# A change to a kernel

A Trainium2 kernel in raw Bass. Each change is traced through the code before it is run; then its result is given, and at the end why.

## The inputs

The reference program's inputs, by name, type and shape:

~~~text
L0_attn_a_x: float32 [16, 256, 256]
L0_attn_a_Wq: float32 [256, 256]
L0_attn_a_Wk: float32 [256, 256]
L0_attn_a_Wv: float32 [256, 256]
L0_attn_a_Wo: float32 [256, 256]
L0_attn_b_Wq: float32 [16, 256]
L0_attn_b_Wk: float32 [16, 256]
L0_attn_b_Wog: float32 [256, 256]
L0_attn_b_Wig: float32 [256, 256]
L0_attn_b_g_weight: float32 [256]
L0_ffn_gate_cp: float32 [2033]
L0_ffn_up_cp: float32 [2033]
L0_ffn_down_cp: float32 [2033]
~~~

## The kernel

This version passes the check below. Parts that the changes do not touch are left out, as marked.

~~~python
from contextlib import ExitStack
import numpy as np
import concourse.bass as bass
from concourse import mybir
ACT = mybir.ActivationFunctionType
ALU = mybir.AluOpType
AX = mybir.AxisListType
F32 = mybir.dt.float32
F32R = mybir.dt.float32r
BF16 = mybir.dt.bfloat16
P = 128
B = 16
S = 256
D = 256
NT = B * S // P
TB = S // P
CT = D // P
H = 16
DK = D // H
HH = 8
NP = H // 2
EPS = 1e-5
NEG = -3.0e38
INTER = 1024
MT = INTER // P
N_CTRL = 2033
WIN = 6
FRONT = 2
BACK = 3
N_CP = FRONT + N_CTRL + BACK
KG = 16
NG = 7
GR = NG * KG
# ... lines 34 to 43 stand in the diff
    n = INTER * D
    t = np.linspace(0.0, N_CTRL - 1.0, n, dtype=np.float64)
    i = np.clip(np.floor(t).astype(np.int64), 0, N_CTRL - 2)
    f = (t - i).astype(np.float32).astype(np.float64)
    coef = [
        0.5 * (-f + 2 * f * f - f * f * f),
        0.5 * (2 - 5 * f * f + 3 * f * f * f),
        0.5 * (f + 4 * f * f - 3 * f * f * f),
        0.5 * (-f * f + f * f * f),
    ]
    rows = np.arange(n) // D
    base = 127 * (rows // 64) + 2 * (rows % 64) - FRONT
    phi = np.zeros((n, WIN))
    for k in range(4):
        m = np.clip(i + k - 1, 0, N_CTRL - 1) - base
        assert m.min() >= 0 and m.max() < WIN
        np.add.at(phi, (np.arange(n), m), coef[k])
    phi = phi.reshape(MT, P, D, WIN).transpose(0, 1, 3, 2)
    return np.ascontiguousarray(phi.reshape(MT, P, WIN * D).astype(np.float32))
def decay_windows():
    w = np.zeros((GR, 6, S), np.float32)
    run, start, krun, kstart, qwin, kwin = (w[:, n] for n in range(6))
    for g in range(4):
        r = slice(KG * g, KG * g + KG)
# ... lines 68 to 72 left out
    for g, ref, length in ((4, 64, 64), (5, 192, 64), (6, 128, 128)):
        r = slice(KG * g, KG * g + KG)
# ... lines 75 to 81 left out
def build(nc, x, a_wq, a_wk, a_wv, a_wo, b_wq, b_wk, b_wog, b_wig, g_weight, cps, phi, windows, out):
    outer = ExitStack()
    with outer:
        def sb(name, shape, dt, where=outer):
            return where.enter_context(nc.sbuf_tensor(name, shape, dt))
        sems = {}
        def sem(name):
            sems[name] = outer.enter_context(nc.semaphore(name))
            return sems[name]
        bank = [outer.enter_context(nc.psum_tensor(f"bank{n}", [P, 512], F32)) for n in range(4)]
        pair_a = outer.enter_context(nc.psum_tensor("pair_a", [P, 2, 512], F32))
        pair_b = outer.enter_context(nc.psum_tensor("pair_b", [P, 2, 512], F32))
        bank_t, bank_p, bank_o, bank_y = bank
        prep_bank = bank + [pair_a[:, 0], pair_a[:, 1], pair_b[:, 0], pair_b[:, 1]]
# ... lines 96 to 103 left out
        wqk_hi = sb("wqk_hi", [P, 2, CT, GR], F32R)
        wqk_lo = sb("wqk_lo", [P, 2, CT, GR], F32R)
        st = sb("st", [P, 2, TB, 6], F32)
        mv = sb("mv", [P, 2, TB, 2], F32)
        ve = sb("ve", [P, 2, TB], F32)
        rs = sb("rs", [P, 2, TB], F32)
        negm = sb("negm", [P, 2, TB], F32)
        nmr = sb("nmr", [P, 2, TB], F32)
        quarter = sb("quarter", [P, 1], F32)
        spline = sb("spline", [P, 3 * MT, D], F32)
        wnat = spline[:, 0:6 * CT, :].rearrange("p (w o) c -> p w o c", w=6)
        bnat = spline[0:KG, 6 * CT:6 * CT + 2, :]
        with ExitStack() as at:
            wq, wk, wv, wo = ((sb(n + "_hi", [P, CT, D], F32R, at), sb(n + "_lo", [P, CT, D], F32R, at))
                              for n in ("wq", "wk", "wv", "wo"))
            cpw = sb("cpw", [P, 3, MT, WIN], F32, at)
            basis = sb("basis", [P, 2, WIN, P], F32, at)
            prod = sb("prod", [P, WIN, P], F32, at)
            xn = sb("xn", [P, TB, D], F32, at)
# ... lines 123 to 131 stand in the diff
            oT = sb("oT", [P, 2, 2, S], F32, at)
            rden = sb("rden", [P, 2, TB, HH], F32, at)
            att = sb("att", [P, TB, D], F32, at)
            attT_hi = sb("attT_hi", [P, CT, S], F32R, at)
            attT_lo = sb("attT_lo", [P, CT, S], F32R, at)
        with ExitStack() as ft:
            wg_hi = sb("wg_hi", [P, CT, INTER], F32R, ft)
            wg_lo = sb("wg_lo", [P, CT, INTER], F32R, ft)
            wu_hi = sb("wu_hi", [P, CT, INTER], F32R, ft)
            wu_lo = sb("wu_lo", [P, CT, INTER], F32R, ft)
            wd_hi = sb("wd_hi", [P, MT, D], F32R, ft)
            wd_lo = sb("wd_lo", [P, MT, D], F32R, ft)
            xn_f = sb("xn_f", [P, 2 * TB, D], F32, ft)
            fT_hi = sb("fT_hi", [P, 2, CT, 2 * S], F32R, ft)
            fT_lo = sb("fT_lo", [P, 2, CT, 2 * S], F32R, ft)
            gact = sb("gact", [P, 2, 2 * S], F32, ft)
            inter = sb("inter", [P, 2, 2 * S], F32, ft)
            in_hi = sb("in_hi", [P, 2, 2 * S], F32R, ft)
            in_lo = sb("in_lo", [P, 2, 2 * S], F32R, ft)
# ... lines 151 to 159 left out
            am_hi = sb("am_hi", [P, TB, S], F32R, ft)
            am_lo = sb("am_lo", [P, TB, S], F32R, ft)
            junk = sb("junk", [P, D], F32, ft)
            ssq = sb("ssq", [P, TB], F32, ft)
            vs = sb("vs", [P, TB], F32, ft)
            rr = sb("rr", [P, TB], F32, ft)
        row = iter(range(3 * MT))
        def gwork(n, parts=P):
            r = next(row)
            for _ in range(n - 1):
                next(row)
            return spline[0:parts, r:r + n, :]
        gx0, gx1, am, rms, gact_o = (gwork(2) for _ in range(5))
        gx = (gx0, gx1)
        qk = gwork(2, GR)
        qs, kt, ks, dt, dec, qwn, kwn, dq, dk, fq, fk = (gwork(1, GR)[:, 0] for _ in range(11))
        heads = nc.dram_tensor("heads", [2, 2, 4, HH, DK, S], F32, kind="Internal").ap()
        s_x = [sem(f"x_loaded{n}") for n in range(4)]
        s_w = sem("weights_loaded")
# ... lines 179 to 185 stand in the diff
        per = {}
        def counted(name, n):
            s = sem(name)
            per[s.name] = n
            return s
        a_bn, a_mv, a_ve = counted("a_bn", 2), counted("a_mv", 2), counted("a_ve", 1)
        a_xn = counted("a_xn", 2)
        a_xl = counted("a_xl", 1)
        a_qkl = counted("a_qkl", 2)
        a_mx = counted("a_mx", NP)
        a_m = counted("a_m", 4)
        a_mh, a_ml = counted("a_mh", 2), counted("a_ml", 2)
        a_rd, a_at = counted("a_rd", 2), counted("a_at", 2)
        a_atl = counted("a_atl", 1)
        a_res = counted("a_res", 1)
        by_dve = [a_bn, a_mv, a_ve, a_xn, a_xl, a_qkl, a_mx, a_m, a_mh, a_ml, a_rd, a_at, a_atl, a_res]
        a_rs, a_pm = counted("a_rs", 1), counted("a_pm", NP)
        a_sp4 = counted("a_spl", 9)
        by_pool = [a_rs, a_pm, a_sp4]
        a_xh, a_qkh = counted("a_xh", 1), counted("a_qkh", 2)
        a_v, a_e = counted("a_v", 1), counted("a_e", NP)
        a_o, a_ath = counted("a_o", 2), counted("a_ath", 1)
        a_pr = counted("a_pr", 3)
        by_act = [a_pr, a_xh, a_qkh, a_v, a_e, a_o, a_ath]
        a_xT, a_qkp, a_vp = counted("a_xT", 1), counted("a_qkp", 2), counted("a_vp", 1)
# ... lines 211 to 220 stand in the diff
        s_out = sem("out_stored")
        def ffn_semaphores(tag):
            f = Signals()
            def own(n, count):
                return counted(f"{tag}_{n}", count)
            f.bn, f.mv, f.ve, f.xn, f.xl = own("bn", 4), own("mv", 4), own("ve", 1), own("xn", 4), own("xl", 2)
            f.up, f.il, f.res = own("up", MT), own("il", MT), own("res", 2)
            f.dve = [f.bn, f.mv, f.ve, f.xn, f.xl, f.up, f.il, f.res]
            f.rs = own("rs", 1)
            f.pool = [f.rs]
            f.xh, f.si, f.ih = own("xh", 2), own("si", MT), own("ih", MT)
            f.act = [f.xh, f.si, f.ih]
            f.xT, f.gp, f.upp, f.dp = own("xT", 2), own("gp", MT), own("upp", MT), own("dp", MT)
            f.pe = [f.xT, f.gp, f.upp, f.dp]
            return f
        f1, f2 = ffn_semaphores("f1"), ffn_semaphores("f2")
        def gla_semaphores():
            f = Signals()
            def own(n, count=1):
                return counted(f"g_{n}", count)
# ... lines 241 to 258 left out
        def upto(s, b, k):
            return per[s.name] * (b + LEAD) + k
        def mm3(pe, dst, l_hi, l_lo, r_hi, r_lo, first, last):
            pe.matmul(dst, l_hi, r_hi, start=first, stop=False)
            pe.matmul(dst, l_hi, r_lo, start=False, stop=False)
            return pe.matmul(dst, l_lo, r_hi, start=False, stop=last)
# ... lines 265 to 267 left out
        bank_y4 = bank_y[:, :].rearrange("p (t h w) -> p t h w", t=TB, h=HH)
# ... lines 269 to 304 left out
        def _(sp):
            sp.dma_start(X[:, 0:TB, :], x_t[:, 0:TB, :]).then_inc(s_x[0], 16)
            for n, w in enumerate((a_wq, a_wk, a_wv, a_wo, b_wog, b_wig)):
                sp.dma_start(wnat[:, n], w.rearrange("(o p) c -> p o c", p=P)).then_inc(s_w, 16)
            for n, w in enumerate((b_wq, b_wk)):
                sp.dma_start(bnat[:, n, :], w).then_inc(s_w, 16)
            sp.dma_start(X[:, TB:2 * TB, :], x_t[:, TB:2 * TB, :]).then_inc(s_x[1], 16)
            sp.dma_start(basis[:, 0], phi_t[0, :, :, 0:P]).then_inc(a_phi, 16)
            for w in range(3):
                for half in range(2):
                    window = bass.AP(tensor=cps.tensor, offset=w * N_CP + 127 * half,
                                     ap=[[2, 64], [254, MT], [1, WIN]])
                    sp.dma_start(cpw[64 * half:64 * half + 64, w], window).then_inc(s_cp, 16)
            sp.dma_start(X[:, 2 * TB:4 * TB, :], x_t[:, 2 * TB:4 * TB, :]).then_inc(s_x[2], 16)
            lead(sp, a_stk + a_md + a_wr + [a_phi])
            def stack_half(b, u, h, after_use=True):
                sp.wait_ge(a_qkh, upto(a_qkh, b, h + 1))
                sp.sem_inc(passed_sp, 1)
                sp.wait_ge(a_qkl, upto(a_qkl, b, h + 1))
                sp.sem_inc(passed_sp, 1)
                if after_use:
                    sp.wait_ge(a_stp, upto(a_stp, b - 2, 4 * h + 4))
# ... lines 327 to 349 stand in the diff
            sp.dma_start(X[:, 4 * TB:, :], x_t[:, 4 * TB:, :]).then_inc(s_x[3], 16)
            def period(b, j, u, prev=True, nxt=True, nxt2=True, nxt3=True):
                max_rows(b, u, 1)
                if nxt:
                    sp.wait_ge(a_sp4, upto(a_sp4, b - 1, 9))
                    sp.sem_inc(passed_sp, 1)
                    tile = j + u
                    sp.dma_start(basis[:, 1 - u], phi_t[bass.ds(tile, 1), :, :, (1 - u) * P:(1 - u) * P + P]
                                 .rearrange("j p m c -> (j p) m c")).then_inc(a_phi, 16)
                if nxt2:
                    stack_half(b + 2, u, 0)
                if nxt:
                    max_rows(b + 1, 1 - u, 0)
                if nxt2:
                    stack_half(b + 2, u, 1)
            run_periods(sp, period)
            sp.wait_ge(s_fturn, 1)
            sp.dma_start(gw_row[:, :], g_weight.rearrange("(o c) -> o c", o=1).to_broadcast([P, D])
                         ).then_inc(s_gload, 16)
            sp.dma_start(win[:, :, :], windows).then_inc(s_gload, 16)
            with sp.Fori(0, PAIRS) as g:
                sp.wait_ge(f2.res, upto(f2.res, g, 2))
                sp.dma_start(out_t[:, bass.ds(2 * TB * g, 2 * TB), :],
                             X[:, bass.ds(2 * TB * g, 2 * TB), :]).then_inc(s_out, 16)
            sp.wait_ge(s_out, 16 * PAIRS)
        @block.gpsimd
        def _(pool):
# ... lines 377 to 384 left out
            pool.memset(V[:, :, :, :, DK:DK + 1], 1.0).then_inc(s_const, 1)
            pool.memset(V[:, :, :, :, DK + 1:32], 0.0).then_inc(s_const, 1)
# ... lines 387 to 390 left out
            pool.wait_ge(s_ident, 2)
            pool.tensor_copy(ident16[:, :], ident[:, :]).then_inc(s_const, 1)
            def rstd(b, u):
                pool.wait_ge(a_ve, upto(a_ve, b, 1))
                pool.tensor_tensor(rs[:, u, :], ve[:, u, :], half_neg[:, 0, :], ALU.pow).then_inc(a_rs, 1)
            def mask(b, p):
                pool.wait_ge(a_e, upto(a_e, b, p + 1))
                pool.sem_inc(passed_pool, 1)
                diag = prob[:, p % 2, :, 0:2 * P].rearrange("p h (t q) -> p h t q", t=2)
                pool.affine_select(out=diag, in_=diag, compare_op=ALU.is_ge, fill=0.0, base=0,
                                   pattern=[[0, 2], [0, 2], [1, P]], channel_multiplier=-1).then_inc(a_pm, 1)
            def spline_rows(b, j, u, w):
                steps = 3 * w
                pool.wait_ge(a_pr, upto(a_pr, b, w + 1))
                pool.tensor_tensor(prod[:, 0:3], prod[:, 0:3], prod[:, 3:6], ALU.add).then_inc(a_sp4, 1)
                pool.wait_ge(a_sp4, upto(a_sp4, b, steps + 1))
                pool.tensor_tensor(prod[:, 0], prod[:, 0], prod[:, 1], ALU.add).then_inc(a_sp4, 1)
                pool.wait_ge(a_sp4, upto(a_sp4, b, steps + 2))
# ... lines 409 to 425 stand in the diff
                for p in range(NP):
                    mask(b, p)
                    if p == 4 and nxt3:
                        rstd(b + 3, 1 - u)
                    if p in (2, 4, 7):
                        spline_rows(b, j, u, p // 3)
            run_periods(pool, period)
            def ffn(f):
                def rstd4(g):
                    pool.wait_ge(f.ve, upto(f.ve, g, 1))
                    pool.tensor_tensor(rs[:, :, :], ve[:, :, :], half_neg[:, :, :], ALU.pow).then_inc(f.rs, 1)
                def run():
                    with pool.Fori(1, PAIRS) as g:
                        rstd4(g)
                return rstd4, run
            def g_rstd(n, u):
                pool.wait_ge(g_.ve, upto(g_.ve, n, 1))
                pool.tensor_tensor(rs[:, u, :], ve[:, u, :], half_neg[:, 0, :], ALU.pow).then_inc(g_.rs, 1)
# ... lines 444 to 514 left out
        def _(pe):
# ... lines 516 to 518 left out
            for n in range(6):
                dst = prep_bank[n][:, :].rearrange("p (c o) -> p c o", c=CT)
                for o in range(CT):
                    for c in range(CT):
                        t = pe.transpose(dst[:, c, P * o:P * o + P], wnat[:, n, o, P * c:P * c + P], ident[:, :])
# ... lines 524 to 534 left out
                        i = pe.transpose(bank_t[:, S * c + P * t:S * c + P * t + P], xn[:, t, P * c:P * c + P], ident[:, :])
                i.then_inc(a_xT, 1)
            def proj_qk(b, u, h):
                for n, w in enumerate((wq, wk)):
                    for c in range(CT):
                        cols = slice(P * h, P * h + P)
                        i = mm3(pe, bank_p[:, S * n:S * n + S], w[0][:, c, cols], w[1][:, c, cols],
                                xT_hi[:, u, c, :], xT_lo[:, u, c, :], c == 0, c == CT - 1)
                i.then_inc(a_qkp, 1)
            def proj_v(b, u):
                for t in range(TB):
                    for c in range(CT):
                        tok = slice(P * t, P * t + P)
                        i = mm3(pe, bank_y[:, D * t:D * t + D], xT_hi[:, u, c, tok], xT_lo[:, u, c, tok],
                                wv[0][:, c, :], wv[1][:, c, :], c == 0, c == CT - 1)
                i.then_inc(a_vp, 1)
            def scores(b, u, p, both=False):
                h = p // 4
                if p % 4 == 0:
# ... lines 554 to 564 stand in the diff
            def turn_max(b, h):
                pe.wait_ge(a_m, upto(a_m, b, 2 * h + 2))
                for t in range(TB):
                    i = pe.transpose(bank_t[0:HH, P * t:P * t + P], mx2[:, h, t, :], ident[:, :])
                i.then_inc(a_mT, 1)
# ... lines 570 to 582 stand in the diff
                if p == 0:
                    pe.wait_ge(a_v, upto(a_v, b, 1))
                if p % 4 == 0:
                    pe.wait_ge(a_o, upto(a_o, b, p // 4))
                g = (p % 4) // 2
                for n in range(2):
                    at = 32 * ((2 * p + n) % 4)
                    pe.matmul(bank_o[at:at + 32, S * g:S * g + S], V[:, u, 0, 2 * p + n, :],
                              prob[:, p % 2, n, P:3 * P], start=True, stop=False, tile_position=(0, at))
                for n in range(2):
                    at = 32 * ((2 * p + n) % 4)
                    i = pe.matmul(bank_o[at:at + 32, S * g + P:S * g + S], V[:, u, 1, 2 * p + n, :],
                                  prob[:, p % 2, n, 0:P], start=False, stop=True, tile_position=(0, at))
                i.then_inc(a_pv, 1)
            def turn_o(b, h):
                pe.wait_ge(a_o, upto(a_o, b, h + 1))
                for t in range(TB):
                    for g in range(2):
                        i = pe.transpose(bank_y[:, S * t + P * g:S * t + P * g + P], oT[:, h, g, P * t:P * t + P],
# ... lines 602 to 609 left out
            def proj_out(b):
                pe.wait_ge(a_atl, upto(a_atl, b, 1))
                for t in range(TB):
                    for c in range(CT):
                        tok = slice(P * t, P * t + P)
                        i = mm3(pe, bank_p[:, D * t:D * t + D], attT_hi[:, c, tok], attT_lo[:, c, tok],
                                wo[0][:, c, :], wo[1][:, c, :], c == 0, c == CT - 1)
                i.then_inc(a_y, 1)
            for b in range(2):
                if b:
                    pe.wait_ge(a_xl, upto(a_xl, b - 1, 1))
                turn_x(b, b)
                pe.wait_ge(a_xl, upto(a_xl, b, 1))
                if b:
                    pe.wait_ge(a_qkl, upto(a_qkl, b - 1, 2))
                proj_qk(b, b, 0)
                pe.wait_ge(a_qkl, upto(a_qkl, b, 1))
                if b == 0:
                    proj_qk(b, b, 1)
                else:
# ... lines 630 to 640 stand in the diff
            pe.wait_ge(a_mx, upto(a_mx, 0, NP))
# ... lines 642 to 647 stand in the diff
                        pe.wait_ge(a_ml, upto(a_ml, b, 1))
                        turn_x(b + 2, u)
                    if p == 1:
                        if nxt2:
                            pe.wait_ge(a_xl, upto(a_xl, b + 2, 1))
                        else:
                            pe.wait_ge(a_ml, upto(a_ml, b, 1))
                        turn_max(b, 1)
                    if p == 2 and prev:
                        pe.wait_ge(a_at, upto(a_at, b - 1, 1))
                        turn_o(b - 1, 1)
                    if p == 3:
                        if prev:
                            pe.wait_ge(a_ml, upto(a_ml, b, 2))
                            turn_att(b - 1)
                        if nxt2:
                            pe.wait_ge(a_xl, upto(a_xl, b + 2, 1))
                            pe.wait_ge(a_res, upto(a_res, b - 2, 1))
                            pe.wait_ge(a_qkl, upto(a_qkl, b + 1, 2))
# ... lines 667 to 669 left out
                        if not prev:
                            pe.wait_ge(a_v, upto(a_v, 0, 1))
                        proj_v(b + 1, 1 - u)
                    if p == 5:
                        if nxt2:
                            pe.wait_ge(a_qkl, upto(a_qkl, b + 2, 1))
                            proj_qk(b + 2, u, 1)
                        if nxt:
                            pe.wait_ge(a_ml, upto(a_ml, b, 2))
                            pe.wait_ge(a_atl, upto(a_atl, b - 1, 1))
                            turn_max(b + 1, 0)
                    if p == 6:
                        if nxt:
                            pe.wait_ge(a_v, upto(a_v, b + 1, 1))
                        else:
                            pe.wait_ge(a_at, upto(a_at, b - 1, 2))
                        turn_o(b, 0)
                    if p == 7 and prev:
                        if nxt2:
# ... lines 689 to 696 stand in the diff
            turn_o(B - 1, 1)
            turn_att(B - 1)
            pe.wait_ge(a_res, upto(a_res, B - 2, 1))
            proj_out(B - 1)
            def turn_spline(fills):
                for n in fills:
                    if n >= 8:
                        pe.wait_ge(s_flo, n - 7)
                    for c in range(CT):
                        for r in range(2):
                            i = pe.transpose(fill_bank[n % 8][:, 2 * P * c + P * r:2 * P * c + P * r + P],
                                             spline[:, 2 * n + r, P * c:P * c + P], ident[:, :])
                    i.then_inc(s_fturn, 1)
            def ffn(f, tail):
                def turn_in(g, h):
                    pe.wait_ge(f.xn, upto(f.xn, g, 4))
                    pe.wait_ge(f.xl, upto(f.xl, g, h))
                    for c in range(CT):
# ... lines 715 to 718 left out
                def inner(dst, w_hi, w_lo, u, m):
                    cols = slice(P * m, P * m + P)
                    for c in range(CT):
                        i = mm3(pe, dst, w_hi[:, c, cols], w_lo[:, c, cols], fT_hi[:, u, c, :], fT_lo[:, u, c, :],
                                c == 0, c == CT - 1)
                    return i
                def down(g, m):
# ... lines 726 to 728 left out
                    for t in range(2 * TB):
                        tok = slice(P * t, P * t + P)
                        dst = (bank_o, bank_y)[t // TB][:, D * (t % TB):D * (t % TB) + D]
                        i = mm3(pe, dst, in_hi[:, m % 2, tok], in_lo[:, m % 2, tok], wd_hi[:, m, :], wd_lo[:, m, :],
                                m == 0 and t % TB == 0, m == MT - 1 and t % TB == TB - 1)
                    i.then_inc(f.dp, 1)
                def period(g, u, prev=True, nxt=True):
                    pe.wait_ge(f.xl, upto(f.xl, g, 2))
                    for m in range(MT):
                        pe.wait_ge(f.si, upto(f.si, g, m - 1))
                        inner(pair_a[:, m % 2, :], wg_hi, wg_lo, u, m).then_inc(f.gp, 1)
# ... lines 740 to 768 left out
            def g_products(n):
                pe.wait_ge(g_.qkl, upto(g_.qkl, n, 1))
                pe.wait_ge(g_.am, upto(g_.am, n - 1, 1))
                for t in range(TB):
                    keys = slice(P * t, P * t + P)
                    i = mm3(pe, pair_a[:, 0, S * t:S * t + S], qk_hi[:, 1, keys], qk_lo[:, 1, keys],
                            qk_hi[:, 0, :], qk_lo[:, 0, :], True, True)
                i.then_inc(g_.ap, 1)
            def g_values(n, u):
                pe.wait_ge(g_.xl, upto(g_.xl, n, 1))
                pe.wait_ge(g_.wl, upto(g_.wl, n - 1, 1))
                for t in range(TB):
                    for c in range(CT):
                        tok = slice(P * t, P * t + P)
                        i = mm3(pe, pair_a[:, 1, D * t:D * t + D], gT_hi[:, u, c, tok], gT_lo[:, u, c, tok],
                                wog[0][:, c, :], wog[1][:, c, :], c == 0, c == CT - 1)
                i.then_inc(g_.xw, 1)
            def g_gate_in(n, u):
                pe.wait_ge(g_.rm, upto(g_.rm, n - 2, 2))
                pe.wait_ge(g_.gs, upto(g_.gs, n - 2, 1))
                for q in range(TB):
                    tok = slice(P * q, P * q + P)
# ... lines 791 to 794 left out
            def g_output(n, u):
# ... lines 796 to 798 left out
                for q in range(TB):
                    tok = slice(P * q, P * q + P)
                    for part in range(2):
                        cols = slice(D * part, D * part + D)
# ... lines 803 to 850 left out
        def _(act):
# ... lines 852 to 869 left out
            def copy_qk(b, h, used=True):
                act.wait_ge(a_qkp, upto(a_qkp, b, h + 1))
                if used:
                    act.wait_ge(a_stk[h], upto(a_stk[h], b - 1, 16 * N_STACK))
                act.activation(stage[:, h, 0:4:3, :], bank_p[:, :].rearrange("p (n t) -> p n t", n=2),
                               ACT.Copy).then_inc(a_qkh, 1)
            def copy_v(b, u):
                act.wait_ge(a_vp, upto(a_vp, b, 1))
                act.wait_ge(a_pv, upto(a_pv, b - 2, NP))
                act.activation(V[:, u, :, :, 0:DK], bank_y[:, :].rearrange("p (t h w) -> p t h w", t=TB, h=H),
                               ACT.Copy).then_inc(a_v, 1)
            def exps(b, p):
                act.wait_ge(a_stp, upto(a_stp, b, p + 1))
                act.wait_ge(a_pv, upto(a_pv, b, p - 1))
                act.activation(prob[:, p % 2], pair_a[:, :, P:4 * P], ACT.Exp,
                               scale=DK ** -0.5).then_inc(a_e, 1)
# ... lines 886 to 940 left out
            def split_spline(fills):
                for n in fills:
                    act.wait_ge(s_fturn, n + 1)
                    src = fill_bank[n % 8][:, :]
                    if n < MT:
                        dst = (wg_hi, wu_hi)[n // 4][:, :, 2 * P * (n % 4):2 * P * (n % 4) + 2 * P]
                        act.activation(dst, src.rearrange("p (c o) -> p c o", c=CT), ACT.Copy).then_inc(s_fhi, 1)
                    else:
                        cols = slice(64 * (n - MT), 64 * (n - MT) + 64)
                        for c in range(CT):
                            i = act.activation(wd_hi[:, c::CT, cols], turned_down(src)[:, c], ACT.Copy)
                        i.then_inc(s_fhi, 1)
            def ffn(f, tail):
# ... lines 954 to 958 left out
                def silu(g, m):
                    act.wait_ge(f.gp, upto(f.gp, g, m + 1))
                    act.wait_ge(f.up, upto(f.up, g, m - 1))
                    act.activation(gact[:, m % 2, :], pair_a[:, m % 2, :], ACT.Silu).then_inc(f.si, 1)
# ... lines 963 to 1012 left out
            def g_high_values(n, u):
                act.wait_ge(g_.xw, upto(g_.xw, n, 1))
                act.wait_ge(g_.o, upto(g_.o, n - 2, 2))
                act.activation(val_hi[:, u, :, D:2 * D], pair_a[:, 1, :].rearrange("p (t c) -> p t c", t=TB),
# ... lines 1017 to 1068 left out
                    g_norm(0, 0)
                if m == 2:
                    g_norm(1, 1)
                if m == 3:
                    g_high_turned(0, 0)
                if m == 4:
                    g_high_x(0, 0)
                    g_activate(0)
                if m == 5:
                    g_high_turned(1, 1)
            f1_high, run_f1 = ffn(f1, gla_start)
            f2_high, run_f2 = ffn(f2, lambda m: None)
            split_spline(range(3))
            f1_high(0, 0, 0)
            split_spline(range(3, 6))
            f1_high(0, 0, 1)
            split_spline(range(6, 3 * MT // 2))
            run_f1()
            gla()
# ... lines 1088 to 1097 stand in the diff
                    dve.bn_stats(st[:, u, t, :], X[:, bass.ds(TB * b + t, 1), :]).then_inc(a_bn, 1)
                dve.wait_ge(a_bn, upto(a_bn, b, TB))
                dve.sem_inc(passed_dve, 1)
                for t in range(TB):
                    dve.bn_aggr(mv[:, u, t, :], st[:, u, t, :]).then_inc(a_mv, 1)
                dve.wait_ge(a_mv, upto(a_mv, b, 2))
                dve.tensor_scalar(ve[:, u, :], mv[:, u, :, 1], EPS, None, ALU.add).then_inc(a_ve, 1)
            def normalise(b, u):
                dve.wait_ge(a_rs, upto(a_rs, b, 1))
                dve.wait_ge(a_xT, upto(a_xT, b - 1, 1))
                for t in range(TB):
                    dve.tensor_scalar(xn[:, t, :], X[:, bass.ds(TB * b + t, 1), :], mv[:, u, t, 0:1],
                                      rs[:, u, t:t + 1], ALU.subtract, ALU.mult).then_inc(a_xn, 1)
            def low_weights(n):
                hi, lo = (wq, wk, wv, wo, wog, wig)[n]
                dve.wait_ge(s_prep_hi, n + 1)
                dve.tensor_tensor(lo[:, :, :], prep_bank[n][:, :].rearrange("p (c o) -> p c o", c=CT),
                                  hi[:, :, :].bitcast(F32), ALU.subtract).then_inc(s_prep_lo, 1)
            def low_gla_weights():
                dve.wait_ge(s_prep_hi, 6 + NG)
                turned = prep_bank[6][:, 0:4 * KG].rearrange("p (m k) -> p m k", k=KG)
                for g in range(NG):
                    cols = slice(KG * g, KG * g + KG)
                    i = dve.tensor_tensor(wqk_lo[:, :, :, cols].rearrange("p n c k -> p (n c) k"), turned,
                                          wqk_hi[:, :, :, cols].rearrange("p n c k -> p (n c) k").bitcast(F32),
                                          ALU.subtract)
                i.then_inc(s_prep_lo, 1)
            def low_xT(b, u, used=True):
                dve.wait_ge(a_xh, upto(a_xh, b, 1))
                if used:
                    dve.wait_ge(a_vp, upto(a_vp, b - 2, 1))
                dve.tensor_tensor(xT_lo[:, u], bank_t[:, :].rearrange("p (c t) -> p c t", c=CT),
                                  xT_hi[:, u].bitcast(F32), ALU.subtract).then_inc(a_xl, 1)
            def low_qk(b, h):
                dve.wait_ge(a_qkh, upto(a_qkh, b, h + 1))
                dve.tensor_tensor(stage[:, h, 2:0:-1, :], bank_p[:, :].rearrange("p (n t) -> p n t", n=2),
                                  stage[:, h, 0:4:3, :].bitcast(F32), ALU.subtract).then_inc(a_qkl, 1)
            def maxima(b, p, both=False):
# ... lines 1136 to 1153 stand in the diff
                                         in1=mrow[:, h, 0, :].bitcast(F32), op0=ALU.mult,
                                         op1=ALU.subtract).then_inc(a_ml, 1)
            def divide(b, h):
                dve.wait_ge(a_ot, upto(a_ot, b, h + 1))
                dve.wait_ge(a_at, upto(a_at, b - 1, h + 1))
                dve.reciprocal(rden[:, h], bank_y4[:, :, :, DK]).then_inc(a_rd, 1)
                dve.wait_ge(a_rd, upto(a_rd, b, h + 1))
                dve.wait_ge(a_atT, upto(a_atT, b - 1, 1))
                dst = att[:, :, P * h:P * h + P].rearrange("p t (h w) -> p t h w", w=DK)
                dve.tensor_tensor(dst, bank_y4[:, :, :, 0:DK],
                                  rden[:, h].rearrange("p t (h o) -> p t h o", o=1).to_broadcast([P, TB, HH, DK]),
                                  ALU.mult).then_inc(a_at, 1)
            def low_att(b):
                dve.wait_ge(a_ath, upto(a_ath, b, 1))
                dve.wait_ge(a_y, upto(a_y, b - 1, 1))
                dve.tensor_tensor(attT_lo[:, :, :], bank_t[:, :].rearrange("p (c t) -> p c t", c=CT),
                                  attT_hi[:, :, :].bitcast(F32), ALU.subtract).then_inc(a_atl, 1)
            def residual(b):
                dve.wait_ge(a_y, upto(a_y, b, 1))
# ... lines 1173 to 1184 left out
            low_weights(4)
            low_weights(5)
            low_gla_weights()
            normalise(1, 1)
            low_qk(0, 0)
            low_qk(0, 1)
            low_xT(1, 1, False)
            low_qk(1, 0)
            for p in range(4):
                maxima(0, p, both=True)
            merge_max(0, 0)
            split_max(0, 0)
            low_qk(1, 1)
            for p in range(4, NP):
                maxima(0, p, both=True)
            merge_max(0, 1)
            dve.wait_ge(s_x[2], 16)
            stats(2, 0)
# ... lines 1203 to 1208 stand in the diff
                        split_max(b, 1)
                    if p == 2 and prev:
                        divide(b - 1, 1)
                    if p == 3:
                        if prev:
                            low_att(b - 1)
                    if p == 4 and nxt3:
                        if isinstance(b, int) and b == 1:
                            dve.wait_ge(s_x[3], 16)
                        stats(b + 3, 1 - u)
                    if p == 6:
                        divide(b, 0)
                        if nxt3:
# ... lines 1222 to 1235 stand in the diff
            def split_spline(fills):
                for n in fills:
                    dve.wait_ge(s_fhi, n + 1)
                    src = fill_bank[n % 8][:, :]
                    if n < MT:
                        cols = slice(2 * P * (n % 4), 2 * P * (n % 4) + 2 * P)
                        hi, lo = ((wg_hi, wg_lo), (wu_hi, wu_lo))[n // 4]
                        i = dve.tensor_tensor(lo[:, :, cols], src.rearrange("p (c o) -> p c o", c=CT),
                                              hi[:, :, cols].bitcast(F32), ALU.subtract)
                    else:
                        cols = slice(64 * (n - MT), 64 * (n - MT) + 64)
                        for c in range(CT):
                            i = dve.tensor_tensor(wd_lo[:, c::CT, cols], turned_down(src)[:, c],
                                                  wd_hi[:, c::CT, cols].bitcast(F32), ALU.subtract)
                    i.then_inc(s_flo, 1)
            def ffn(f, tail):
                def stats4(g):
                    for t in range(2 * TB):
                        dve.bn_stats(st[:, t // TB, t % TB, :],
# ... lines 1255 to 1268 left out
                def low_in(g, u, h):
                    dve.wait_ge(f.xh, upto(f.xh, g, h + 1))
                    dve.wait_ge(f.upp, upto(f.upp, g - 2, MT))
                    dst = slice(S * h, S * h + S)
                    dve.tensor_tensor(fT_lo[:, u, :, dst], bank_t[:, :].rearrange("p (c t) -> p c t", c=CT),
                                      fT_hi[:, u, :, dst].bitcast(F32), ALU.subtract).then_inc(f.xl, 1)
# ... lines 1275 to 1340 left out
            def g_masked(n):
                dve.wait_ge(g_.ap, upto(g_.ap, n, 1))
                dve.wait_ge(g_.amh, upto(g_.amh, n - 1, 1))
                dve.scalar_tensor_tensor(out=am, in0=pair_a[:, 0, :].rearrange("p (k t) -> p k t", k=TB), scalar=BIG,
# ... lines 1345 to 1348 left out
            def g_low_values(n, u):
                dve.wait_ge(g_.wh, upto(g_.wh, n, 1))
                dve.tensor_tensor(val_lo[:, u, :, D:2 * D], pair_a[:, 1, :].rearrange("p (t c) -> p t c", t=TB),
# ... lines 1352 to 1440 left out
~~~

## The check

Each version is built for the chip and then run in the instruction-level simulator with its race detector on. The run must end, and the outputs must be finite and agree with the reference within bounds. A version can fail by a data race, a semaphore race, a deadlock, NaN or inf, wrong values, a read of memory that it has not written, or a refusal by the build. The simulator fills memory that was never written with NaN and refuses most reads of bytes that still belong to an earlier tile.

## Change 1, to the kernel above

~~~diff
--- before.py
+++ after.py
@@ -34,10 +34,10 @@
 GROW = 2.0 ** 60
 BIG = 3.0e38
 LEAD = 2
-K_S = 65
-K_ST = 67
-ZROW = 64
-MROW = 65
+HALF = 64
+K_S = 3 * DK
+K_ST = K_S + 2
+PR = HH // 2
 class Signals:
     pass
 def spline_basis():
@@ -123,9 +123,9 @@
             xT_hi = sb("xT_hi", [P, 2, CT, S], F32R, at)
             xT_lo = sb("xT_lo", [P, 2, CT, S], F32R, at)
             stage = sb("stage", [P, 2, 4, S], F32R, at)
-            stack = sb("stack", [K_ST, 2, 2, 2, HH, S], F32R, at)
+            stack = sb("stack", [P, 2, 2, 2, PR, S], F32R, at)
             V = sb("V", [P, 2, TB, H, 32], F32, at)
-            mx = sb("mx", [P, 2, HH, 3], F32, at)
+            mx = sb("mx", [P, 2, 2, PR, 3], F32, at)
             mx2 = sb("mx2", [P, 2, TB, HH], F32, at)
             mrow = sb("mrow", [HH, 2, 2, S], F32R, at)
             prob = sb("prob", [P, 2, 2, 3 * P], F32, at)
@@ -179,7 +179,7 @@
         s_cp = sem("control_points_loaded")
         s_ident = sem("ident_made")
         s_const = sem("constants_made")
-        s_stack, s_stack0 = sem("stack_rows_set"), sem("stack_first_rows_set")
+        s_stack = sem("stack_rows_set")
         s_prep_ps, s_prep_hi, s_prep_lo = sem("prep_turned"), sem("prep_high"), sem("prep_low")
         s_fturn, s_fhi, s_flo = sem("spline_turned"), sem("spline_high"), sem("spline_low")
         s_gc, s_gload = sem("gla_constants_made"), sem("gla_constants_loaded")
@@ -211,10 +211,10 @@
         a_sp, a_mT, a_stp = counted("a_sp", NP), counted("a_mT", 2), counted("a_stp", NP)
         a_pv, a_ot, a_atT, a_y = counted("a_pv", NP), counted("a_ot", 2), counted("a_atT", 1), counted("a_y", 1)
         by_pe = [a_xT, a_qkp, a_vp, a_sp, a_mT, a_stp, a_pv, a_ot, a_atT, a_y]
-        N_STACK = 4
+        N_STACK = 8
         a_wr = [counted(f"a_wr{h}", 16) for h in range(2)]
         a_stk = [counted(f"a_stk{h}", 16 * N_STACK) for h in range(2)]
-        a_md = [counted(f"a_md{h}", 32) for h in range(2)]
+        a_md = [counted(f"a_md{h}", 64) for h in range(2)]
         a_phi = counted("a_phi", 16)
         passed_dve, passed_pool = sem("passed_dve"), sem("passed_pool")
         passed_act, passed_sp = sem("passed_act"), sem("passed_sp")
@@ -327,23 +327,28 @@
                 sp.dma_start(heads[u, h].rearrange("n h d t -> (h d) n t"),
                              stage[:, h].bitcast(F32)).then_inc(a_wr[h], 16)
                 sp.wait_ge(a_wr[h], upto(a_wr[h], b, 16))
-                for r in range(2):
-                    sp.dma_start(stack[DK * r:DK * r + DK, u, h].bitcast(F32),
-                                 heads[u, h, 2 * r:2 * r + 2].rearrange("n h d t -> d (n h) t")).then_inc(a_stk[h], 16)
-                for n in range(2):
-                    sp.dma_start(stack[2 * DK:3 * DK, u, h, n].bitcast(F32),
-                                 heads[u, h, 3 * n].rearrange("h d t -> d h t")).then_inc(a_stk[h], 16)
+                for a in range(2):
+                    for r in range(2):
+                        rows = slice(HALF * a + DK * r, HALF * a + DK * r + DK)
+                        sp.dma_start(stack[rows, u, h].bitcast(F32),
+                                     heads[u, h, 2 * r:2 * r + 2].rearrange("n (i a) d t -> a d (n i) t", a=2)[a]
+                                     ).then_inc(a_stk[h], 16)
+                    rows = slice(HALF * a + 2 * DK, HALF * a + 3 * DK)
+                    for n in range(2):
+                        sp.dma_start(stack[rows, u, h, n].bitcast(F32),
+                                     heads[u, h, 3 * n].rearrange("(i a) d t -> a d i t", a=2)[a]
+                                     ).then_inc(a_stk[h], 16)
             def max_rows(b, u, h):
                 sp.wait_ge(a_ml, upto(a_ml, b, h + 1))
-                for n in range(2):
-                    sp.dma_start(stack[MROW + n:MROW + n + 1, u, h, 0, :, :].bitcast(F32),
-                                 mrow[:, h, n, :].bitcast(F32)).then_inc(a_md[h], 16)
+                for a in range(2):
+                    for n in range(2):
+                        row = HALF * a + K_S + n
+                        sp.dma_start(stack[row:row + 1, u, h, 0, :, :].bitcast(F32),
+                                     mrow[PR * a:PR * a + PR, h, n, :].bitcast(F32)).then_inc(a_md[h], 16)
             for b in range(2):
                 for h in range(2):
-                    if b or h:
-                        sp.wait_ge(s_stack, 4 * b + 2 * h)
-                    else:
-                        sp.wait_ge(s_stack0, 2)
+                    if not h:
+                        sp.wait_ge(s_stack, 2 * b + 2)
                     if b and h:
                         max_rows(0, 0, 0)
                     stack_half(b, b, h, False)
@@ -409,17 +414,8 @@
                 pool.sem_inc(passed_pool, 1)
                 pool.tensor_tensor(spline[:, bass.ds(MT * w + j, 1), P * u:P * u + P], prod[:, 0:1],
                                    prod[:, 2:3], ALU.add).then_inc(a_sp4, 1)
-            def stack_rows(u, h, n):
-                rows = stack[:, u, h].bitcast(F32)
-                pool.memset(rows, 0.0).then_inc(s_stack, 1)
-                pool.wait_ge(s_stack, 2 * n - 1)
-                pool.memset(rows[64:K_ST, 1], 1.0).then_inc(s_stack, 1)
-                pool.wait_ge(s_stack, 2 * n)
-            stack_rows(0, 1, 1)
             rstd(0, 0)
-            stack_rows(1, 0, 2)
             rstd(1, 1)
-            stack_rows(1, 1, 3)
             rstd(2, 0)
             pool.wait_ge(s_prep_lo, 7)
             def period(b, j, u, prev=True, nxt=True, nxt2=True, nxt3=True):
@@ -554,11 +550,15 @@
                     pe.wait_ge(a_stk[h], upto(a_stk[h], b, 16 * N_STACK))
                 pe.wait_ge(a_mx, upto(a_mx, b, p - both))
                 dst = pair_a if both and p % 2 else pair_b
+                for t, at_col in ((1, 0), (0, S)):
+                    for n in range(2):
+                        rows = slice(HALF * n, HALF * n + K_S)
+                        pe.matmul(dst[:, n, at_col:at_col + S], stack[rows, u, h, 0, p % PR, P * t:P * t + P],
+                                  stack[rows, u, h, 1, p % PR, :], start=(t == 1), stop=False,
+                                  tile_position=(HALF * n, 0))
+                return dst
+            def hide_future(dst):
                 for n in range(2):
-                    hd = (2 * p + n) % HH
-                    for t, at_col in ((1, 0), (0, S)):
-                        pe.matmul(dst[:, n, at_col:at_col + S], stack[0:K_S, u, h, 0, hd, P * t:P * t + P],
-                                  stack[0:K_S, u, h, 1, hd, :], start=(t == 1), stop=False)
                     i = pe.matmul(dst[:, n, P:3 * P], ident16[:, :],
                                   causal_neg[:, :, :].rearrange("p a b -> p (a b)"), start=False, stop=True)
                 i.then_inc(a_sp, 1)
@@ -570,13 +570,14 @@
             def shifted(b, u, p):
                 h = p // 4
                 if p % 4 == 0:
-                    pe.wait_ge(a_md[h], upto(a_md[h], b, 32))
+                    pe.wait_ge(a_md[h], upto(a_md[h], b, 64))
                 pe.wait_ge(a_e, upto(a_e, b, p))
-                for n in range(2):
-                    hd = (2 * p + n) % HH
-                    for t, at_col in ((1, 0), (0, S)):
-                        i = pe.matmul(pair_a[:, n, at_col:at_col + S], stack[0:K_ST, u, h, 1, hd, P * t:P * t + P],
-                                      stack[0:K_ST, u, h, 0, hd, :], start=True, stop=True)
+                for t, at_col in ((1, 0), (0, S)):
+                    for n in range(2):
+                        rows = slice(HALF * n, HALF * n + K_ST)
+                        i = pe.matmul(pair_a[:, n, at_col:at_col + S], stack[rows, u, h, 1, p % PR, P * t:P * t + P],
+                                      stack[rows, u, h, 0, p % PR, :], start=True, stop=True,
+                                      tile_position=(HALF * n, 0))
                 i.then_inc(a_stp, 1)
             def weigh(b, u, p):
                 pe.wait_ge(a_pm, upto(a_pm, b, p + 1))
@@ -630,11 +631,11 @@
                     pe.wait_ge(s_prep_lo, 7)
                     pe.wait_ge(s_const, 7)
                     for p in range(4):
-                        scores(0, 0, p, both=True)
+                        hide_future(scores(0, 0, p, both=True))
                     turn_max(0, 0)
                     proj_qk(b, b, 1)
                     for p in range(4, NP):
-                        scores(0, 0, p, both=True)
+                        hide_future(scores(0, 0, p, both=True))
                 if b == 0:
                     pe.wait_ge(s_prep_lo, 4)
                     proj_v(0, 0)
@@ -642,6 +643,8 @@
             def period(b, j, u, prev=True, nxt=True, nxt2=True, nxt3=True):
                 for p in range(NP):
                     shifted(b, u, p)
+                    if nxt:
+                        hide_future(scores(b + 1, 1 - u, p))
                     if p or prev:
                         weigh(b if p else b - 1, u if p else 1 - u, (p - 1) % NP)
                     if p == 0 and nxt2:
@@ -689,8 +692,6 @@
                             pe.wait_ge(a_qkl, upto(a_qkl, b + 2, 2))
                         pe.wait_ge(a_res, upto(a_res, b - 2, 1))
                         proj_out(b - 1)
-                    if nxt:
-                        scores(b + 1, 1 - u, p)
             run_periods(pe, period)
             weigh(B - 1, 1, NP - 1)
             pe.wait_ge(a_at, upto(a_at, B - 1, 1))
@@ -1088,10 +1089,10 @@
             run_f2()
         @block.vector
         def _(dve):
-            rows = stack[:, 0, 0].bitcast(F32)
-            dve.memset(rows, 0.0).then_inc(s_stack0, 1)
-            dve.wait_ge(s_stack0, 1)
-            dve.memset(rows[64:K_ST, 1], 1.0).then_inc(s_stack0, 1)
+            for u in range(2):
+                for a in range(2):
+                    rows = slice(HALF * a + 2 * DK, HALF * a + HALF)
+                    dve.memset(stack[rows, u, :, 1].bitcast(F32), 1.0).then_inc(s_stack, 1)
             lead(dve, by_dve + f1.dve + f2.dve + g_.dve)
             def stats(b, u):
                 for t in range(TB):
@@ -1136,18 +1137,19 @@
                 dve.wait_ge(a_sp, upto(a_sp, b, p + 1))
                 if p % 4 == 0:
                     dve.wait_ge(a_m, upto(a_m, b - 1, 2 * (p // 4) + 2))
-                h, hd = p // 4, (2 * p) % HH
+                h = p // 4
                 src = pair_a if both and p % 2 else pair_b
-                dve.tensor_reduce(mx[:, h, hd:hd + 2, :], src[:, :, 0:3 * P].rearrange("p n (t k) -> p n t k", t=3),
+                dve.tensor_reduce(mx[:, h, :, p % PR, :], src[:, :, 0:3 * P].rearrange("p n (t k) -> p n t k", t=3),
                                   AX.X, ALU.max).then_inc(a_mx, 1)
             def merge_max(b, h):
                 dve.wait_ge(a_mx, upto(a_mx, b, 4 * h + 4))
                 dve.wait_ge(a_mT, upto(a_mT, b - 1, h + 1))
-                dve.tensor_copy(mx2[:, h, 0, :], mx[:, h, :, 2]).then_inc(a_m, 1)
-                dve.tensor_tensor(mx2[:, h, 1, :], mx[:, h, :, 0], mx[:, h, :, 1], ALU.max).then_inc(a_m, 1)
+                both = mx[:, h].rearrange("p a i k -> p (a i) k")
+                dve.tensor_copy(mx2[:, h, 0, :], both[:, :, 2]).then_inc(a_m, 1)
+                dve.tensor_tensor(mx2[:, h, 1, :], both[:, :, 0], both[:, :, 1], ALU.max).then_inc(a_m, 1)
             def split_max(b, h):
                 dve.wait_ge(a_mT, upto(a_mT, b, h + 1))
-                dve.wait_ge(a_md[h], upto(a_md[h], b - 1, 32))
+                dve.wait_ge(a_md[h], upto(a_md[h], b - 1, 64))
                 dve.tensor_scalar(mrow[:, h, 0, :], bank_t[0:HH, 0:S], -1.0, None, ALU.mult).then_inc(a_mh, 1)
                 dve.wait_ge(a_mh, upto(a_mh, b, h + 1))
                 dve.scalar_tensor_tensor(out=mrow[:, h, 1, :], in0=bank_t[0:HH, 0:S], scalar=-1.0,
@@ -1203,6 +1205,12 @@
             normalise(2, 0)
             def period(b, j, u, prev=True, nxt=True, nxt2=True, nxt3=True):
                 for p in range(NP):
+                    if nxt:
+                        maxima(b + 1, p)
+                        if p == 3:
+                            merge_max(b + 1, 0)
+                        if p == 7:
+                            merge_max(b + 1, 1)
                     if p == 0 and nxt2:
                         low_xT(b + 2, u)
                     if p == 1:
@@ -1222,14 +1230,8 @@
                             normalise(b + 3, 1 - u)
                     if p == 7 and prev:
                         residual(b - 1)
-                    if nxt:
-                        if p == 5:
-                            split_max(b + 1, 0)
-                        maxima(b + 1, p)
-                        if p == 3:
-                            merge_max(b + 1, 0)
-                        if p == 7:
-                            merge_max(b + 1, 1)
+                    if p == 5 and nxt:
+                        split_max(b + 1, 0)
                     if nxt2 and p in (3, 5):
                         low_qk(b + 2, p // 4)
             run_periods(dve, period)
~~~

### Trace

**Step 1. Hunks in order.**
- Constants: `HALF`=64, `K_S`=48, `K_ST`=50, `PR`=4. `ZROW` and `MROW` go.
- `stack` becomes [128,2,2,2,4,256], and `mx` becomes [P,2,2,4,3].
- `s_stack0` is dropped. `N_STACK` goes 4→8 and `a_md` 32→64.
- SP: the stack loads are split by `a`, `max_rows` issues four DMAs, and the first-trip `s_stack` waits change.
- Pool: `stack_rows` is removed.
- PE: `scores` is row-tiled and split into `scores` and `hide_future`; `shifted` is row-tiled.
- PE: the prologue wraps the calls, and in `period` scores move from last to directly after `shifted`.
- DVE: four memsets of 1.0; `maxima` and `merge_max` are re-indexed, and `split_max` waits for 64; in `period` `maxima` and `merge_max` move first.

**Step 2. Space and operands.** `stack` per partition was 2·2·2·8·256·4 = 64 KiB and is now 32 KiB, so the buffer shrinks. Operand rows are 0..47 and 64..111 for scores, and 0..49 and 64..113 for shifted. Both start at 0 or 64, matching `tile_position=(HALF * n, 0)`. The Trainium skill asks that the tile row equal the operands' start partition (0/32/64/96), which holds. Outputs start at partition 0, so column 0 fits.

**Step 3. Do two row tiles meet in one bank?** The skill page on PSUM warns that different row tiles writing one bank × quadrant collide. Tile n writes `dst[:, n, ...]`; with `pair_b` [P,2,512] fp32, n selects a 2 KiB bank. Rows 0.. go to bank 0 and rows 64.. to bank 1. `hide_future` then writes bank 1 with a 128-row contraction, which uses the strips the second tile used and is not another disjoint row tile. No pair of concurrent row tiles shares a bank.

**Step 4. Accumulation bits.** For n=0, t=1 has `start=True` at columns 0..255 and clears the bank. Then t=0 with `start=False` finds columns 256..511 clear and overwrites. `hide_future` adds onto columns 128..383. The n=1 sequence has its own bank, so interleaving does not disturb it. In `shifted` both matmuls start, but nothing accumulates afterwards and the data stays.

**Step 5. Do the 48 rows hold the right product?** `copy_qk` fills stage 0 and 3 (q_hi, k_hi); `low_qk` with `2:0:-1` puts q_lo in 2 and k_lo in 1. For r=0 the rows hold (q_hi, k_lo), for r=1 (q_lo, k_hi), and the third block (q_hi, k_hi). The sum is the three-term product. Rows 48 and 49 on side 0 are the two `mrow` parts, and on side 1 they are ones.

**Step 6. Head order.** `"n (i a) d t -> a d (n i) t"[a]` gives half a, slot i the head 2i+a. Strides: i is 2·16·256 = 8192 elements with count 4, and n is 32768 = 4·8192, so (n i) merges into one dimension of 8. At p=5, n=1: slot 1, half 1, head 3, and (2·5+1)%8 = 3, as needed by `V[:, u, 0, 2 * p + n, :]` within its half. `maxima` writes `mx[:, h, n, p % PR]`; merging gives column 4a+i; `turn_max` makes it row 4a+i; `max_rows` sends rows 4a..4a+3 to half a. The order agrees throughout.

**Step 7. Is anything unwritten read?** The former zero fill is gone. Side 0 rows 0..47 come from stack DMAs and 48..49 from `max_rows`. Side 1 rows 0..47 come from DMAs, and 48..49 from memsets over 32..63 and 96..127 for both h. Rows 50..63 are outside `K_ST`, so their missing fill is never seen.

**Step 8. Memset against DMA.** Rows 32..47 of side 1 are set to 1.0, then loaded. The DVE memset order is u=0 (a=0,1), u=1 (a=0,1), one increment each. SP waits `2 * b + 2`: 2 before u=0 and 4 before u=1. DVE is a strict FIFO with updates on completion, so value 2 means both u=0 memsets. For h=1 the same SP queue has already passed the wait, and the memsets cover both h. PE follows through `a_stk`.

**Step 9. Counts.** Stack DMAs: 2·(2+2) = 8, ×16 = 128 = 16·`N_STACK`. `max_rows`: 4·16 = 64, the value in `shifted` and `split_max`. Next batch on `a_md[0]`: it follows `a_ml`, which follows `split_max`'s wait for the previous 64, so batches do not mix.

**Step 10. Reuse of stack.** `stack_half(b+2,u,h)` waits `a_stp` to `4 * h + 4` of b. The increment sits on the last matmul (t=0, n=1). The skill page on TensorE states matmuls finish in program order, so the n=0 tile has finished as well.

**Step 11. Could the moved scores deadlock?** Trip p=0: PE runs `shifted(b,0)`, then `scores(b+1,0)`, needing `a_stk[0]` of b+1 and `a_mx` for (b,8). The stack came from SP's period b−1, before the `max_rows(b,..,0)` that `shifted(b,0)` already needed; the maximum came from DVE p=7 of b−1. DVE's `maxima(b+1,0)` is then met.

p=1: `scores` needs `maxima(b+1,0)`, first on DVE. `turn_max(b,1)` follows on PE, and DVE reaches `split_max(b,1)` after `maxima(b+1,1)`, whose scores PE issued earlier.

p=3: DVE takes `maxima`, `merge_max(b+1,0)` (needs `a_mT` for turn_max(b,0), made in b−1), then `low_att`, which PE's `turn_att` feeds. p=4: scores need `a_stk[1]` of b+1, whose waits (`a_stp` of b−1, 8; `a_qkl` of b+1, 2) belong to period b−1; `maxima(b+1,3)` is done.

p=5: `turn_max(b+1,0)` needs that merge; DVE's `split_max` comes after `maxima(b+1,5)`, and PE has issued scores 5 before `turn_max`. p=7: `maxima`, `merge_max(b+1,1)` (needs turn_max(b,1) from p=1), then `residual(b-1)` after `proj_out`. In the last period `nxt` is false and both sides skip. No cycle appears.

**Step 12. PSUM order after the move.** `scores` in `period` writes `pair_b` only, guarded by `a_mx`. The prologue's odd trips in `pair_a` are drained by `pe.wait_ge(a_mx, upto(a_mx, 0, NP))` before `shifted`. The read of `pair_a` in `exps` is guarded by `a_e`, for which `shifted` waits.

**Step 13. Removed Pool work.** Its waits served only its own memsets; the remaining `rstd` waits on `a_ve`. ACT's period order is in left-out lines and the diff does not alter it.

**Step 14. Weighing.** No fault was found. The riskiest new access is the pair of row-tiled matmuls, closed by `dst[:, n, at_col:at_col + S]`, one bank per tile. The remaining doubt is a builder rule on tiled float32r operands. The forecast is a pass.

Verdict before the run: it passes the check (chance of passing: 83 in 100).

### Result

The version passed the check. It also gave the right result on a Trainium2 chip.

## Why change 1 passed

A near version failed with a data race:

~~~text
RaceCondition: Serialization hazard (Pool instruction with Q7 core 2 writing SBUF partitions 32-47 then Pool instruction with Q7 core 0 writing SBUF partitions 32-47): the earlier instruction is Pool instruction #14 and engine Pool is only synchronized with Pool instructions through #12 when the current instruction issues; two Q7 cores both reading, or both writing, the same 16 SBUF partitions at the same time can corrupt data and hang the Pool engine (seen on trn2 hardware). Make the Pool engine wait for the earlier instruction's completion before it issues the current one.
Earlier instruction:
[cut]
~~~

From that version to this one:

~~~diff
--- before.py
+++ after.py
@@ -415,11 +415,5 @@
                 pool.tensor_tensor(spline[:, bass.ds(MT * w + j, 1), P * u:P * u + P], prod[:, 0:1],
                                    prod[:, 2:3], ALU.add).then_inc(a_sp4, 1)
-            def ones_rows(u):
-                for a in range(2):
-                    rows = slice(HALF * a + 2 * DK, HALF * a + HALF)
-                    pool.memset(stack[rows, u, :, 1].bitcast(F32), 1.0).then_inc(s_stack, 1)
-            ones_rows(0)
             rstd(0, 0)
-            ones_rows(1)
             rstd(1, 1)
             rstd(2, 0)
@@ -1096,4 +1090,8 @@
         @block.vector
         def _(dve):
+            for u in range(2):
+                for a in range(2):
+                    rows = slice(HALF * a + 2 * DK, HALF * a + HALF)
+                    dve.memset(stack[rows, u, :, 1].bitcast(F32), 1.0).then_inc(s_stack, 1)
             lead(dve, by_dve + f1.dve + f2.dve + g_.dve)
             def stats(b, u):
~~~

The easiest break is where rows 32..63 and 96..127 of `stack` are set to ones by instructions that start at partition 32 or 96. The near version did this on Pool with `pool.memset(stack[rows, u, :, 1].bitcast(F32), 1.0)`, and no wait stood between it and the Pool instruction before it.

The rule comes from the message: two Q7 cores must not both write the same 16 partitions at once. Cores are counted from the operand's start partition. In a memset starting at 32, core 0 writes 32-47; in an instruction starting at 0, core 2 does. The pair is therefore a start-0 Pool instruction and the a=0 memset. Likely the earlier one is the `ident16` copy or another start-0 write ahead of `ones_rows(0)`, or `rstd(0, 0)` ahead of `ones_rows(1)`; the message as printed does not name it.

This version issues `dve.memset(...)`, and VectorE has no Q7 cores. SP still waits on `s_stack` at `2 * b + 2`, so the loads into rows 32..47 and 96..111 follow the ones.

The original kernel also wrote from partition 64 on Pool, in `rows[64:K_ST, 1]`. There `pool.wait_ge(s_stack, 2 * n - 1)` held it behind the start-0 memset, and `pool.wait_ge(s_stack, 2 * n)` held the next `rstd` behind it.

The trace in hindsight. The forecast was right. Step 8 decided it on this point: two memset completions per `u`, counted 2 and 4, precede the DMAs that overwrite part of those rows.

Step 13 is false in "served only its own memsets": the wait at `2 * n` also kept the following start-0 `rstd` off partitions that the start-64 memset was writing. Removing it is sound because the memset left Pool with it. No step names the Q7 core hazard, so the near version's fault went unexamined.

The pass settles the doubt in step 14 about tiled float32r operands. Step 13's remark on ACT rested on left-out lines.

To carry over. When a fill of a partition slice moves between engines or loses a wait, check on Pool whether neighbouring instructions start at other partitions, since different Q7 cores then touch the same 16 partitions and need a completion wait between them.
